# A change to a kernel

A Trainium2 kernel in raw Bass. Each change is traced through the code before it is run; then its result is given, and at the end why.

## The inputs

From the reference program:

~~~python
kernel_name = 'mk_flamingo_gated_d4_seqx_r8_5a6b1c'
~~~

The reference program's inputs, by name, type and shape:

~~~text
x: float32 [8, 56, 256]
ctx_2048: float32 [8, 1500, 256]
mask_BxS2_ik0: int32 [8, 1500]
mask_BxS2_bf1: bool [8, 1500]
g_xattn: float32 [4]
g_ffn: float32 [4]
L0_xattn_Wq: float32 [256, 256]
L0_xattn_bq: float32 [256]
L0_xattn_Wk: float32 [256, 256]
L0_xattn_bk: float32 [256]
L0_xattn_Wv: float32 [256, 256]
L0_xattn_bv: float32 [256]
L0_xattn_Wo: float32 [256, 256]
L0_xattn_bo: float32 [256]
L0_xattn_ln_gamma: float32 [256]
L0_xattn_ln_beta: float32 [256]
L0_xattn_residual_scale: float32 []
L0_ffn_w_gate_router: float32 [8, 256]
L0_ffn_w_gate_proj: float32 [8, 96, 256]
L0_ffn_w_up_proj: float32 [8, 96, 256]
L0_ffn_w_down_proj: float32 [8, 256, 96]
L1_xattn_Wq: float32 [256, 256]
L1_xattn_Wk: float32 [256, 64]
L1_xattn_Wv: float32 [256, 64]
L1_xattn_Wo: float32 [256, 256]
L1_ffn_gate_w: float32 [32, 256]
L1_ffn_Wg: float32 [32, 96, 256]
L1_ffn_Wu: float32 [32, 96, 256]
L1_ffn_Wd: float32 [32, 256, 96]
L2_xattn_Wq: float32 [256, 256]
L2_xattn_Wg: float32 [256, 256]
L2_xattn_bg: float32 [256]
L2_xattn_Wkv: float32 [512, 256]
L2_xattn_Wo: float32 [256, 256]
L2_ffn_W_router: float32 [256, 8]
L2_ffn_We_gate: float32 [8, 256, 176]
L2_ffn_We_up: float32 [8, 256, 176]
L2_ffn_We_down: float32 [8, 176, 256]
L2_ffn_Ws_gate: float32 [256, 352]
L2_ffn_Ws_up: float32 [256, 352]
L2_ffn_Ws_down: float32 [352, 256]
L3_xattn_Wq: float32 [256, 256]
L3_xattn_bq: float32 [256]
L3_xattn_Wkv: float32 [256, 512]
L3_xattn_bkv: float32 [512]
L3_xattn_Wp: float32 [256, 256]
L3_xattn_bp: float32 [256]
L3_ffn_wa: float32 [256, 16]
L3_ffn_rg: float32 [16, 256, 128]
L3_ffn_rgb: float32 [16, 128]
L3_ffn_rw1: float32 [16, 256, 128]
L3_ffn_rb1: float32 [16, 128]
L3_ffn_rw2: float32 [16, 128, 256]
L3_ffn_rb2: float32 [16, 256]
L3_ffn_sg: float32 [2, 256, 128]
L3_ffn_sgb: float32 [2, 128]
L3_ffn_sw1: float32 [2, 256, 128]
L3_ffn_sb1: float32 [2, 128]
L3_ffn_sw2: float32 [2, 128, 256]
L3_ffn_sb2: float32 [2, 256]
~~~

## The kernel

This version passes the check below. Parts that the changes do not touch are left out, as marked.

~~~python
import math
import numpy as np
import concourse.bass as bass
from concourse import mybir
from contextlib import ExitStack
FP32 = mybir.dt.float32
BF16 = mybir.dt.bfloat16
U32 = mybir.dt.uint32
I32 = mybir.dt.int32
U8 = mybir.dt.uint8
ALU = mybir.AluOpType
ACT = mybir.ActivationFunctionType
X_AXIS = mybir.AxisListType.X
XY_AXES = mybir.AxisListType.XY
B, S, D = 8, 56, 256
N_TOK = B * S
TT, NT = 112, 4
T = 1500
# ... lines 19 to 26 left out
class Stage:
# ... lines 28 to 33 left out
    def sem(self, name):
        self.semaphores.append(self.stack.enter_context(self.nc.semaphore(f"{self.name}_{name}")))
        return self.semaphores[-1]
    def sems(self, name, n):
        return [self.sem(f"{name}{k}") for k in range(n)]
# ... lines 39 to 59 left out
def in_order(engine, sem, start=0):
    count = [start]
    def link(instruction):
        count[0] += 1
        instruction.then_inc(sem, 1)
        engine.wait_ge(sem, count[0])
        return count[0]
    return link
# ... lines 68 to 92 left out
def norm_stage(P, k):
    nc = P.nc
    with Stage(nc, f"norm{k}") as st:
# ... lines 96 to 102 left out
        xn_ready, turned_done = st.sem("xn_ready"), st.sems("turned_done", KT)
        block = st.block()
        @block.vector
        def _(dve):
            link = in_order(dve, dve_step)
# ... lines 108 to 132 left out
def ffn_stage(P, k, E, n, F, routing, weight_e, biased=False):
    nc, dram = P.nc, P.dram
    with Stage(nc, f"ffn{k}") as st:
# ... lines 136 to 163 left out
        w_loaded, act_ready, gate_done = st.sems("w_loaded", 2), st.sems("act_ready", 2), st.sems("gate_done", 2)
        up_done, h_ready = st.sems("up_done", 2), st.sems("h_ready", 2)
        down_done, acc_done = st.sems("down_done", 2), st.sems("acc_done", 2)
# ... lines 167 to 221 left out
        def _(act):
# ... lines 223 to 225 left out
            elif routing == "sigmoid":
# ... lines 227 to 240 left out
        def _(dve):
            link = in_order(dve, dve_step)
# ... lines 243 to 253 left out
            else:
# ... lines 255 to 270 left out
                elif routing == "sigmoid":
# ... lines 272 to 330 left out
def xattn0_stage(P):
    nc, dram = P.nc, P.dram
    HH = 8
    with Stage(nc, "xa0") as st:
# ... lines 335 to 337 left out
        mask_i = st.sb("mask_i", [KP, B * KN], I32)
        keep = st.sb("keep", [KP, B * KN])
# ... lines 340 to 343 left out
        ctxT = [st.sb(f"ctxT{s}", [128, KT, T]) for s in range(2)]
        kT = [st.sb(f"kT{s}", [128, 2, T]) for s in range(2)]
# ... lines 346 to 351 left out
        num, den, rden, unit = (st.sb(n, [128, S]) for n in ("num", "den", "rden", "unit"))
# ... lines 353 to 359 left out
        loaded, ctx_loaded = st.sem("loaded"), st.sems("ctx_loaded", 2)
        q_done, q_ready = st.sem("q_done"), st.sem("q_ready")
        proj_done, proj_free = st.sems("proj_done", 2), st.sems("proj_free", 2)
        qblk_ready, att_done = st.sems("qblk_ready", 2), st.sems("att_done", 2)
        score_done, clip_done = st.sems("score_done", 3), st.sems("clip_done", 3)
        exp_done, pv_done, acc_done = st.sems("exp_done", 3), st.sems("pv_done", 3), st.sems("acc_done", 3)
        den_done, taken = st.sem("den_done"), st.sems("taken", 2)
        dve_step, scale_ready = st.sem("dve_step"), st.sems("scale_ready", 2)
# ... lines 368 to 376 left out
        def _(sp):
# ... lines 378 to 382 left out
            with sp.Fori(0, B // 2) as i:
# ... lines 384 to 388 left out
        def _(pe):
# ... lines 390 to 396 left out
            with pe.Fori(0, B // 2) as i:
                for s in range(2):
# ... lines 399 to 414 left out
                    def weigh(m):
# ... lines 416 to 431 left out
                    for m in range(M):
# ... lines 433 to 437 left out
                        if m >= 2:
                            weigh(m - 2)
                        if m == KN + 4:
                            total(0)
                    weigh(M - 2)
                    weigh(M - 1)
                    total(1)
            pe.wait_ge(taken[1], B + 1)
# ... lines 446 to 451 left out
        def _(pool):
            nc.gpsimd.memset(zeros[:], 0.0).then_inc(zeros_ready, 1)
            pool.wait_ge(zeros_ready, 1)
            with pool.Fori(0, B // 2) as i:
# ... lines 456 to 478 left out
        def _(act):
# ... lines 480 to 483 left out
            with act.Fori(0, B // 2) as i:
# ... lines 485 to 504 left out
        def _(dve):
            link = in_order(dve, dve_step)
# ... lines 507 to 509 left out
            with dve.Fori(0, B // 2) as i:
                for s in range(2):
# ... lines 512 to 520 left out
                    def take(h):
# ... lines 522 to 534 left out
                        done(nc.vector.tensor_reduce(den[:], den_m[:].rearrange("p a q -> p q a"), X_AXIS, ALU.add))
                        done(nc.vector.tensor_reduce(num[:], num_m[:].rearrange("p a q -> p q a"), X_AXIS, ALU.add))
                        done(nc.vector.reciprocal(rden[:], den[:]))
                        done(nc.vector.tensor_tensor(unit[:], den[:], rden[:], ALU.mult))
# ... lines 539 to 550 left out
            link = in_order(dve, dve_step, 2 + 9 * 2 * B)
# ... lines 552 to 568 left out
def xattn1_stage(P):
    nc, dram = P.nc, P.dram
    G, HG, GD = 4, 4, 64
    R, NR = 128, 7
    KA = GD + 3
    with Stage(nc, "xa1") as st:
# ... lines 575 to 579 left out
        ctxT = [st.sb(f"ctxT{s}", [128, KT, T]) for s in range(2)]
        kA = [st.sb(f"kA{s}", [KA, T]) for s in range(2)]
        v = [st.sb(f"v{s}", [KP, KN, GD]) for s in range(2)]
        qA = [st.sb(f"qA{s}", [KA, G, HG, S]) for s in range(2)]
        keep = [st.sb(f"keep{s}", [GD + 1, T], U8) for s in range(2)]
        probs = [st.sb(f"probs{r}", [R, T]) for r in range(2)]
        probsT = [st.sb(f"probsT{r}", [KP, KN, R]) for r in range(2)]
        negmax, den, rden = st.sb("negmax", [R, NR]), st.sb("den", [R, NR]), st.sb("rden", [R, NR])
        num_m = st.sb("num_m", [GD, G, HG, S])
        score_ps = st.ps("score", [128, 3, 512])
        turn_ps = [st.ps(f"turn{r}", [128, 512]) for r in range(2)]
        pv_ps = st.ps("pv", [GD, 1024])
        proj_ps = st.ps("proj", [128, 512])
        loaded, ctx_loaded, keep_loaded = st.sem("loaded"), st.sems("ctx_loaded", 2), st.sems("keep_loaded", 2)
        q_done, q_ready = st.sem("q_done"), st.sem("q_ready")
        proj_done, proj_free = st.sem("proj_done"), st.sem("proj_free")
        qA_ready, mask_ready, pv_done = st.sems("qA_ready", 2), st.sems("mask_ready", 2), st.sems("pv_done", 2)
        score_done, max_done, exp_done, norm_done = (st.sem("score_done"), st.sem("max_done"), st.sem("exp_done"),
                                                     st.sem("norm_done"))
        turn_done, turn_free = st.sems("turn_done", 2), st.sems("turn_free", 2)
# ... lines 600 to 607 left out
        def _(sp):
# ... lines 609 to 615 left out
            with sp.Fori(0, B // 2) as i:
# ... lines 617 to 622 left out
        def _(pe):
# ... lines 624 to 632 left out
            with pe.Fori(0, B // 2) as i:
# ... lines 634 to 685 left out
            pe.wait_ge(taken, B + 1)
# ... lines 687 to 692 left out
        def _(pool):
            with pool.Fori(0, B // 2) as i:
# ... lines 695 to 703 left out
        def _(act):
# ... lines 705 to 707 left out
            with act.Fori(0, B // 2) as i:
                for s in range(2):
# ... lines 710 to 723 left out
                    for r in range(NR):
                        act.wait_ge(max_done, NR * b + r + 1)
                        nc.scalar.activation(probs[r % 2][:], score_ps[:, :, 0:KC], ACT.Exp, bias=negmax[:, r:r + 1],
                                             accum_out=den[:, r:r + 1]).then_inc(exp_done, 1)
# ... lines 728 to 731 left out
        def _(dve):
# ... lines 733 to 740 left out
            with dve.Fori(0, B // 2) as i:
                for s in range(2):
# ... lines 743 to 747 left out
                    for r in range(NR):
# ... lines 749 to 755 left out
                        nc.vector.reciprocal(rden[:, r:r + 1], den[:, r:r + 1]).then_inc(dve_step, 1)
# ... lines 757 to 772 left out
def xattn2_stage(P):
    nc, dram = P.nc, P.dram
    with Stage(nc, "xa2") as st:
# ... lines 776 to 781 left out
        ctxT = [st.sb(f"ctxT{s}", [128, KT, T]) for s in range(2)]
# ... lines 783 to 791 left out
        loaded, ctx_loaded = st.sem("loaded"), st.sems("ctx_loaded", 2)
        q_done, q_low, q_exp, gate_done, gate_ready = (st.sem("q_done"), st.sem("q_low"), st.sem("q_exp"),
                                                       st.sem("gate_done"), st.sem("gate_ready"))
        kv_done, low_done, relu_done, exp_done = (st.sems(n, RING) for n in ("kv_done", "low_done", "relu_done", "exp_done"))
        fk_done, used = st.sems("fk_done", RING), st.sems("used", RING)
        v_done = st.sems("v_done", RING)
        sum_done, sum_read, out_done, out_read = st.sems("sum_done", 2), st.sem("sum_read"), st.sem("out_done"), st.sem("out_read")
# ... lines 799 to 804 left out
        def _(sp):
# ... lines 806 to 809 left out
            with sp.Fori(0, B // 2) as i:
# ... lines 811 to 815 left out
        def _(pe):
# ... lines 817 to 825 left out
            with pe.Fori(0, B // 2) as i:
# ... lines 827 to 860 left out
            pe.wait_ge(out_read, B + 1)
# ... lines 862 to 867 left out
        def _(act):
# ... lines 869 to 875 left out
            with act.Fori(0, B // 2) as i:
# ... lines 877 to 886 left out
        def _(dve):
# ... lines 888 to 898 left out
            with dve.Fori(0, B // 2) as i:
# ... lines 900 to 937 left out
def xattn3_stage(P):
    nc = P.nc
    P.kT_dram = nc.dram_tensor("k_parts", (3, D, B, T), BF16).ap()
    P.qT_dram = nc.dram_tensor("q_parts", (3, D, N_TOK), BF16).ap()
    with Stage(nc, "xa3") as keep:
        values = keep.sb("values", [128, B * KN * D])
        P.v32 = values[0:KP].rearrange("p (n d) -> p n d", d=D)
        halves = values[0:KP].bitcast(BF16).rearrange("p (a n) -> p a n", a=4)
        P.v8 = values[0:KP].bitcast(BF16)[:, 0:B * KN * D].rearrange("p (n d) -> p n d", d=D)
# ... lines 947 to 955 left out
def xattn3_keys(P):
    nc, dram = P.nc, P.dram
    KE = KP + 1
    with Stage(nc, "xa3k") as st:
        wkv, bkv = st.sb("wkv", [128, KT, 2 * D]), st.sb("bkv", [128, 2 * D])
        ident16 = st.sb("ident16", [128, 128], BF16)
        ctxT = [st.sb(f"ctxT{s}", [128, KT, T]) for s in range(2)]
# ... lines 963 to 967 left out
        turned = [st.sb(f"turned{h}", [128, T], BF16) for h in range(2)]
# ... lines 969 to 971 left out
        turn_ps = [st.ps(f"turn{h}", [128, 2, 1024], BF16) for h in range(2)]
        loaded, ctx_loaded, ident_ready = st.sem("loaded"), st.sems("ctx_loaded", 2), st.sem("ident_ready")
        kv_done, kv_read = st.sems("kv_done", RING), st.sems("kv_read", RING)
        dve_step, ints_ready, khat_done = st.sem("dve_step"), st.sem("ints_ready"), st.sem("khat_done")
        part_done, rest_done = st.sems("part_done", 3), st.sems("rest_done", 2)
        turn_done, copied, stored = st.sems("turn_done", 2), st.sems("copied", 2), st.sems("stored", 2)
# ... lines 978 to 983 left out
        def steps(engine, batch):
            with engine.Fori(0, B // 2 - 1) as i:
                for s in range(2):
                    batch(2 * i + s, s, 2)
            batch(B - 2, 0, 1)
            batch(B - 1, 1, 0)
        @block.sync
        def _(sp):
# ... lines 992 to 1003 left out
            with sp.Fori(0, B // 2 - 1) as i:
# ... lines 1005 to 1008 left out
            for b in range(B - 2, B):
                store(b)
            for h in range(2):
                sp.wait_ge(stored[h], 16 * 3 * B + 1)
        @block.tensor
        def _(pe):
# ... lines 1015 to 1022 left out
            def turn(b, x):
# ... lines 1024 to 1030 left out
            def batch(b, s, more):
                turns = {5: 0, 9: 1, 11: 2}
                for n in range(KN):
                    if n + RING < KN:
                        if more:
                            project(b + 1, 1 - s, n + RING)
                    elif more == 2:
                        project(b + 2, s, n + RING - KN)
                    if n in turns:
                        turn(b, turns[n])
# ... lines 1041 to 1048 left out
        def _(pool):
# ... lines 1050 to 1052 left out
            def batch(b, s, more):
                pool.wait_ge(part_done[1], b + 1)
                nc.gpsimd.tensor_tensor(kb[s][:], kb[s][:], part[1][:], ALU.subtract).then_inc(rest_done[1], 1)
                if more:
                    khat(b + 1, 1 - s)
            khat(0, 0)
            steps(pool, batch)
        @block.scalar
        def _(act):
            def batch(b, s, more):
                for x, source in enumerate((khat_done, rest_done[0], rest_done[1])):
                    act.wait_ge(source, b + 1)
                    nc.scalar.activation(part[x][:], kb[s][:], ACT.Copy).then_inc(part_done[x], 1)
                    for h in range(2):
                        act.wait_ge(turn_done[h], 3 * b + x + 1)
                        act.wait_ge(stored[h], 16 * (3 * b + x) + 1)
                        nc.scalar.activation(turned[h][:].rearrange("p (a n t) -> p a n t", a=2, n=6),
                                             turn_ps[h][:, :, 0:6 * KE].rearrange("p a (n t) -> p a n t", t=KE)[:, :, :, 0:KP], ACT.Copy)\
                            .then_inc(copied[h], 1)
            steps(act, batch)
        @block.vector
        def _(dve):
            def read(b, s, n):
                dve.wait_ge(kv_done[n % RING], RU * b + n // RING + 1)
                nc.vector.tensor_tensor(kb[s][:, n, :], kv_ps[n % RING][0:KP, 0:D], bkv[0:KP, 0:D], ALU.add)
                nc.vector.tensor_tensor(P.v32[:, bass.ds(b * KN + n, 1), :].rearrange("p o d -> p (o d)"),
                                        kv_ps[n % RING][0:KP, D:2 * D], bkv[0:KP, D:2 * D], ALU.add)\
                    .then_inc(kv_read[n % RING], 1)
            def quantise(b, s, after_another):
                dve.wait_ge(kv_read[RING - 1], RU * b + RU + 1)
                count = [0]
                def done(ins):
                    count[0] += 1
                    ins.then_inc(dve_step, 1)
                    dve.wait_ge(dve_step, 6 * b + count[0] + 1)
                done(nc.vector.tensor_reduce(scale[s][:].rearrange("p n h -> p (n h)"), by_head(kb[s][:]), X_AXIS, ALU.max,
                                             apply_absolute_value=True))
                done(nc.vector.tensor_scalar(scale[s][:], scale[s][:], 1.0 / 127.0, 1e-8, ALU.mult, ALU.max))
                done(nc.vector.reciprocal(inv[s][:], scale[s][:]))
                if after_another:
                    dve.wait_ge(khat_done, b)
                done(nc.vector.tensor_tensor(by_head(ints[:]), by_head(kb[s][:]), wide(inv[s][:]), ALU.mult))
                nc.vector.tensor_scalar(ints[:], ints[:], ROUND, -ROUND, ALU.add, ALU.add).then_inc(ints_ready, 1)
                largest(b, done)
            def largest(b, done):
                done(nc.vector.tensor_reduce(vmax_b[:], P.v32[:, bass.ds(b * KN, KN), :].rearrange("p n d -> p d n"), X_AXIS, ALU.max,
                                             apply_absolute_value=True))
                done(nc.vector.tensor_tensor(P.vmax[:], P.vmax[:], vmax_b[:], ALU.max))
            def batch(b, s, more):
                if more:
                    dve.wait_ge(part_done[2], b + 1)
                for n in range(KN):
                    if more:
                        read(b + 1, 1 - s, n)
                    if n == 7:
                        dve.wait_ge(part_done[0], b + 1)
                        nc.vector.tensor_tensor(kb[s][:], kb[s][:], part[0][:], ALU.subtract).then_inc(rest_done[0], 1)
                if more:
                    quantise(b + 1, 1 - s, True)
            dve.wait_ge(loaded, 32)
            nc.vector.tensor_copy(ident16[:], P.ident[:]).then_inc(ident_ready, 1)
            nc.vector.memset(P.vmax[:], 0.0).then_inc(dve_step, 1)
            for n in range(KN):
                read(0, 0, n)
            quantise(0, 0, False)
            steps(dve, batch)
def xattn3_values_queries(P):
    nc, dram = P.nc, P.dram
    with Stage(nc, "xa3q") as st:
        wq, bq = st.sb("wq", [128, KT, D]), st.sb("bq", [128, D])
        vscaled = [st.sb(f"vscaled{r}", [KP, KN, D]) for r in range(2)]
        vinv, vdiag = st.sb("vinv", [128, 2]), st.sb("vdiag", [128, 2, 128])
        vinv_row = st.sb("vinv_row", [KP, D])
        q, qi, = st.sb("q", [TT, NT, D]), st.sb("qi", [TT, NT, D])
        scale, inv = st.sb("scale", [TT, NT, H]), st.sb("inv", [TT, NT, H])
        part = [st.sb(f"part{x}", [TT, NT, D], BF16) for x in range(3)]
        ident16 = st.sb("ident16", [128, 128], BF16)
        partT = st.sb("partT", [128, 3, 2, N_TOK], BF16)
        q_ps = st.ps("q_ps", [128, NT, D])
        vt_ps, row_ps = st.ps("vt", [128, 512]), st.ps("row", [128, 512])
        turn_ps = [st.ps(f"turn{r}", [128, 1024], BF16) for r in range(2)]
        loaded, q_done, vt_done = st.sem("loaded"), st.sem("q_done"), st.sem("vt_done")
# ... lines 1135 to 1141 stand in the diff
                if b > first:
                    engine.wait_ge(rounded_v[r], b - first)
                engine.tensor_tensor(vscaled[r][:], P.v32[:, b * KN:(b + 1) * KN, :],
                                     vinv_row[:].unsqueeze(1).broadcast_to([KP, KN, D]), ALU.mult).then_inc(scaled_v[r], 1)
                engine.wait_ge(scaled_v[r], b - first + 1)
                if r:
                    engine.wait_ge(scaled_v[0], b // 2 + 1)
                engine.tensor_scalar(P.v8[:, b * KN:(b + 1) * KN, :], vscaled[r][:], ROUND, -ROUND, ALU.add, ALU.add).then_inc(rounded_v[r], 1)
        @block.sync
        def _(sp):
            sp.dma_start(wq[:], dram["x3_wq"].rearrange("(c p) n -> p c n", p=128)).then_inc(loaded, 16)
            sp.dma_start(bq[:], dram["x3_bq"]).then_inc(loaded, 16)
            for x in range(3):
                sp.wait_ge(copied, 2 * x + 2)
                sp.dma_start(P.qT_dram[x].rearrange("(h p) t -> p h t", p=128), partT[:, x]).then_inc(stored, 16)
            sp.wait_ge(stored, 48)
        @block.tensor
        def _(pe):
            load_wait(pe, loaded, 2)
            for j in range(NT):
                for c in range(KT):
                    last = nc.tensor.matmul(q_ps[0:TT, j, :], P.xnT[:, c, j * TT:(j + 1) * TT], wq[:, c, :],
                                            start=(c == 0), stop=(c == KT - 1))
            last.then_inc(q_done, 1)
            pe.wait_ge(parts_done, 1)
            for x in range(3):
                for h in range(2):
                    k = 2 * x + h
                    if k >= 2:
                        pe.wait_ge(copied, k - 1)
                    for j in range(NT):
                        last = nc.tensor.transpose(turn_ps[k % 2][:, j * TT:(j + 1) * TT], part[x][:, j, h * 128:(h + 1) * 128],
                                                   ident16[0:TT, 0:TT])
                    last.then_inc(turn_done, 1)
            for h in range(2):
                last = nc.tensor.transpose(vt_ps[:, h * KP:(h + 1) * KP], P.vmax[:, h * 128:(h + 1) * 128], P.ident[0:KP, 0:KP])
            last.then_inc(vt_done, 1)
            pe.wait_ge(diag_done, 1)
            for h in range(2):
                last = nc.tensor.matmul(row_ps[0:KP, h * 128:(h + 1) * 128], P.ones[:, 0:KP], vdiag[:, h, :], start=True, stop=True)
            last.then_inc(row_done, 1)
        @block.scalar
        def _(act):
            for k in range(6):
                act.wait_ge(turn_done, k + 1)
                nc.scalar.activation(partT[:, k // 2, k % 2, :], turn_ps[k % 2][:, 0:N_TOK], ACT.Copy).then_inc(copied, 1)
        @block.vector
        def _(dve):
            link = in_order(dve, dve_step)
            load_wait(dve, loaded, 2)
            nc.vector.tensor_copy(ident16[:], P.ident[:])
            dve.wait_ge(q_done, 1)
            link(nc.vector.tensor_tensor(q[:], q_ps[0:TT], bq[0:TT, :].unsqueeze(1).broadcast_to([TT, NT, D]), ALU.add))
            link(nc.vector.tensor_scalar(q[:], q[:], 0.25, None, ALU.mult))
            def groups(t):
                return t.rearrange("p j (h e) -> p (j h) e", e=HD)
            def wide(t):
                return t.rearrange("p j h -> p (j h)").unsqueeze(2).broadcast_to([TT, NT * H, HD])
            link(nc.vector.tensor_reduce(scale[:].rearrange("p j h -> p (j h)"), groups(q[:]), X_AXIS, ALU.max, apply_absolute_value=True))
            link(nc.vector.tensor_scalar(scale[:], scale[:], 1.0 / 127.0, 1e-8, ALU.mult, ALU.max))
            link(nc.vector.reciprocal(inv[:], scale[:]))
            link(nc.vector.tensor_tensor(groups(qi[:]), groups(q[:]), wide(inv[:]), ALU.mult))
            link(nc.vector.tensor_scalar(qi[:], qi[:], ROUND, -ROUND, ALU.add, ALU.add))
            link(nc.vector.tensor_tensor(groups(q[:]), groups(qi[:]), wide(scale[:]), ALU.mult))
            for x in range(2):
                link(nc.vector.tensor_copy(part[x][:], q[:]))
                link(nc.vector.tensor_tensor(q[:], q[:], part[x][:], ALU.subtract))
            nc.vector.tensor_copy(part[2][:], q[:]).then_inc(parts_done, 1)
            dve.wait_ge(vt_done, 1)
            link(nc.vector.tensor_reduce(P.v_scale[:], vt_ps[:, 0:2 * KP].rearrange("p (h t) -> p h t", h=2), X_AXIS, ALU.max))
            link(nc.vector.tensor_scalar(P.v_scale[:], P.v_scale[:], 1.0 / 127.0, 1e-8, ALU.mult, ALU.max))
            link(nc.vector.reciprocal(vinv[:], P.v_scale[:]))
            for h in range(2):
                last = nc.vector.tensor_scalar(vdiag[:, h, :], P.ident[:], vinv[:, h:h + 1], None, ALU.mult)
            last.then_inc(diag_done, 1)
            dve.wait_ge(row_done, 1)
            nc.vector.tensor_copy(vinv_row[:], row_ps[0:KP, 0:D]).then_inc(inv_ready, 1)
            dve.wait_ge(inv_ready, 1)
            quantise(nc.vector, 0, 0, VB)
        @block.gpsimd
        def _(pool):
            pool.wait_ge(inv_ready, 1)
            quantise(nc.gpsimd, 1, VB, B)
def attend_order(*streams):
    return [(name, k) for _, name, k in sorted((first + k * step, name, k) for name, count, first, step in streams for k in range(count))]
def xattn3_attend(P):
    nc, dram = P.nc, P.dram
    NK = B * KN
    CHUNK = 2 * KC
    NC = B * T // CHUNK
    NA = NT * NC
    NG = NK // 3
    PER_A, PER_G = NA // 2, NG // 2
    QUARTERS = 4
# ... lines 1236 to 1246 stand in the diff
        qB = [st.sb(f"qB{s}", [128, N_TOK], BF16) for s in range(2)]
        vpad = P.vpad
        zeros, ones16 = st.sb("zeros", [KP, N_TOK], BF16), st.sb("ones16", [KP, HD], BF16)
        ident16 = st.sb("ident16", [128, 128], BF16)
        e = [st.sb(f"e{r}", [KP, 3, N_TOK]) for r in range(2)]
        r8 = [st.sb(f"r8{r}", [KP, 3, N_TOK], BF16) for r in range(2)]
        negmax, esum = ([st.sb(f"{n}{s}", [TT, NT, NC]) for s in range(2)] for n in ("negmax", "esum"))
        diff, corr = st.sb("diff", [TT, NT, NC]), st.sb("corr", [TT, NT, NC])
        negm, m_rest = st.sb("negm", [TT, NT]), st.sb("m_rest", [TT, NT])
        m_parts = st.sb("m_parts", [TT, NT, MROWS], BF16)
        den, rden_h = st.sb("den", [TT, NT]), st.sb("rden_h", [TT, NT])
        ln255 = st.sb("ln255", [128, 1])
        first_ps = [st.ps(f"first{p}", [128, 2, 512]) for p in range(2)]
# ... lines 1260 to 1266 stand in the diff
        keys_scored, keys_exp = st.sem("keys_scored"), st.sem("keys_exp")
        split_done, mT_done, m_ready = st.sem("split_done"), st.sem("mT_done"), st.sem("m_ready")
        diff_done, corr_done = st.sem("diff_done"), st.sem("corr_done")
        round_done, pv_done = st.sems("round_done", 2), st.sems("pv_done", 2)
        dve_step, half_done, half_read = st.sem("dve_step"), st.sem("half_done"), st.sem("half_read")
        pool_step = st.sem("pool_step")
        st.start_at_one(first_summed, keys_exp, round_done, pv_done)
        block = st.block()
        @block.sync
        def _(sp):
            def load_queries(t, loaded, row):
                for g in range(6):
                    sp.dma_start(t[g * HD:(g + 1) * HD, :], P.qT_dram[Q_PART[g], bass.ds(row, HD), :]).then_inc(loaded, 16)
            def load_keys(s, quarter, row):
                b0, nb = quarter * B // QUARTERS, B // QUARTERS
                for g in range(6):
                    sp.dma_start(kS[s][g * HD:(g + 1) * HD, b0 * T:(b0 + nb) * T].rearrange("p (b t) -> p b t", b=nb),
                                 P.kT_dram[K_PART[g], bass.ds(row, HD), b0:b0 + nb, :]).then_inc(k_loaded[s][quarter], 16)
            for s in range(2):
                load_queries(qA[s], qA_loaded[s], s * HD)
                for quarter in range(QUARTERS):
                    load_keys(s, quarter, s * HD)
                load_queries(qB[s], qB_loaded[s], s * HD)
            with sp.Fori(0, H // 2 - 1) as i:
                for s in range(2):
                    h = 2 * i + s
                    sp.wait_ge(first_scored[1], PER_A * h + PER_A)
                    load_queries(qA[s], qA_loaded[s], (h + 2) * HD)
                    for quarter in range(QUARTERS):
                        sp.wait_ge(keys_scored, NG * h + GQ * (quarter + 1))
                        load_keys(s, quarter, (h + 2) * HD)
                    load_queries(qB[s], qB_loaded[s], (h + 2) * HD)
        @block.gpsimd
# ... lines 1300 to 1305 stand in the diff
            for s in range(2):
                nc.gpsimd.tensor_tensor(vpad[s][:, :, s * HD:(s + 1) * HD], P.v8[:, :, s * HD:(s + 1) * HD], ones_wide, ALU.mult)\
                    .then_inc(vpad_ready[s], 1)
            with pool.Fori(0, H // 2 - 1) as i:
                for s in range(2):
                    h = 2 * i + s
                    pool.wait_ge(pv_done[1], PER_G * h + PER_G + 1)
                    nc.gpsimd.tensor_tensor(vpad[s][:, :, bass.ds(i % 4 * (2 * HD) + s * HD, HD)], P.v8[:, :, 0:HD], P.v8[:, :, 0:HD],
                                            ALU.subtract).then_inc(pool_step, 1)
                    pool.wait_ge(pool_step, 3 + h + 1)
                    nc.gpsimd.tensor_tensor(vpad[s][:, :, bass.ds((i + 1) % 4 * (2 * HD) + s * HD, HD)], P.v8[:, :, bass.ds((h + 2) * HD, HD)],
                                            ones_wide, ALU.mult).then_inc(vpad_ready[s], 1)
        @block.tensor
        def _(pe):
            def first(h, s, hs, a):
                p, c, j = a % 2, a // NT, a % NT
                if a == 0:
                    pe.wait_ge(qA_loaded[s], 96 * hs + 96)
                if a % (NA // QUARTERS) == 0:
                    pe.wait_ge(k_loaded[s][a // (NA // QUARTERS)], 96 * hs + 96)
                pe.wait_ge(first_summed[p], PER_A * h + a // 2 + 1)
                for k in range(2):
                    t0 = c * CHUNK + k * KC
                    last = nc.tensor.matmul(first_ps[p][0:TT, k, 0:KC], qA[s][:, j * TT:(j + 1) * TT],
                                            kS[s][:, t0:t0 + KC], start=True, stop=True)
                last.then_inc(first_scored[p], 1)
            def turn(h):
                pe.wait_ge(split_done, h + 1)
                pe.wait_ge(keys_exp, NG * h + 1)
                for j in range(NT):
                    last = nc.tensor.transpose(mT_ps[:, j * TT:(j + 1) * TT], m_parts[:, j, :], ident16[0:TT, 0:TT])
                last.then_inc(mT_done, 1)
            def keys(h, s, hs, g):
                if g == 0:
                    pe.wait_ge(m_ready, h + 1)
                    pe.wait_ge(qB_loaded[s], 96 * hs + 96)
                pe.wait_ge(keys_exp, NG * h + g + 1)
                for k in range(3):
                    t0 = (3 * g + k) * KP
                    last = nc.tensor.matmul(keys_ps[0:KP, k, 0:N_TOK], kS[s][:, t0:t0 + KP], qB[s][:], start=True, stop=True)
                last.then_inc(keys_scored, 1)
            def weigh(h, s, hs, g):
                if g == 0:
                    pe.wait_ge(vpad_ready[s], hs + 1)
                pe.wait_ge(round_done[g % 2], PER_G * h + g // 2 + 2)
                for k in range(3):
                    last = nc.tensor.matmul(out_ps[:, 0:N_TOK], vpad[s][:, 3 * g + k, :], r8[g % 2][:, k, :],
                                            start=False, stop=False, skip_group_check=True)
                last.then_inc(pv_done[g % 2], 1)
            def head(i, s, more=2):
# ... lines 1356 to 1365 stand in the diff
                        keys(h, s, i, k + 2)
                    elif what == "keys" and more:
                        keys(*following, k + 2 - NG)
# ... lines 1369 to 1382 stand in the diff
                nc.tensor.matmul(out_ps[:, 0:N_TOK], zeros[:, 0:128], zeros[:], start=True, stop=False, skip_group_check=True)
                with pe.Fori(4 * half, 4 + 3 * half) as i:
                    for s in range(2):
                        head(i, s)
                if half:
                    head(H // 2 - 1, 0, more=1)
                    head(H // 2 - 1, 1, more=0)
                nc.tensor.matmul(out_ps[:, 0:N_TOK], zeros[:, 0:128], zeros[:], start=False, stop=True, skip_group_check=True)\
                    .then_inc(half_done, 1)
        @block.scalar
        def _(act):
            def first(h, s, a):
                p, c, j = a % 2, a // NT, a % NT
                act.wait_ge(max_done, NA * h + a + 1)
                nc.scalar.activation(first_ps[p][0:TT, :, 0:KC], first_ps[p][0:TT, :, 0:KC], ACT.Exp,
                                     bias=negmax[s][:, j, c:c + 1], accum_out=esum[s][:, j, c:c + 1]).then_inc(first_summed[p], 1)
            def rows(h, s):
                act.wait_ge(mT_done, h + 1)
                nc.scalar.activation(qB[s][QROWS:QROWS + MROWS, :], mT_ps[:, 0:N_TOK], ACT.Copy).then_inc(m_ready, 1)
            def correction(h):
                act.wait_ge(diff_done, h + 1)
                nc.scalar.activation(corr[:], diff[:], ACT.Exp).then_inc(corr_done, 1)
            def exponential(h, g):
                act.wait_ge(keys_scored, NG * h + g + 1)
                act.wait_ge(round_done[g % 2], PER_G * h + g // 2 + 1)
                nc.scalar.activation(e[g % 2][:], keys_ps[0:KP, :, 0:N_TOK], ACT.Exp, bias=ln255[0:KP, :]).then_inc(keys_exp, 1)
            def head(i, s, more=2):
                h = 2 * i + s
                for what, k in attend_order(*ACT_ORDER):
                    if what == "exp":
                        exponential(h, k)
                    elif what == "first" and k + AHEAD < NA and more:
                        first(h + 1, 1 - s, k + AHEAD)
                    elif what == "first" and k + AHEAD >= NA and more == 2:
                        first(h + 2, s, k + AHEAD - NA)
                    elif what == "rows" and more:
                        rows(h + 1, 1 - s)
                    elif what == "corr" and more:
                        correction(h + 1)
            act.wait_ge(prep, 1)
            for a in range(NA):
                first(0, 0, a)
            for a in range(AHEAD):
                first(1, 1, a)
                if a == 0:
                    rows(0, 0)
                    correction(0)
            for half in range(2):
                with act.Fori(4 * half, 4 + 3 * half) as i:
                    for s in range(2):
                        head(i, s)
                if half:
                    head(H // 2 - 1, 0, more=1)
                    head(H // 2 - 1, 1, more=0)
        @block.vector
        def _(dve):
            def first(h, s, a):
                p, c, j = a % 2, a // NT, a % NT
                dve.wait_ge(first_scored[p], PER_A * h + a // 2 + 1)
                nc.vector.tensor_reduce(negmax[s][:, j, c:c + 1], first_ps[p][0:TT, :, 0:KC], XY_AXES, ALU.max, negate=True)\
                    .then_inc(max_done, 1)
            def split(h, s):
                steps = [0]
                def done(ins):
                    steps[0] += 1
                    ins.then_inc(dve_step, 1)
                    dve.wait_ge(dve_step, 8 * h + steps[0])
                dve.wait_ge(max_done, NA * h + NA)
                done(nc.vector.tensor_reduce(negm[:], negmax[s][:], X_AXIS, ALU.min))
                done(nc.vector.tensor_copy(m_parts[:, :, 0], negm[:]))
                done(nc.vector.tensor_tensor(m_rest[:], negm[:], m_parts[:, :, 0], ALU.subtract))
                done(nc.vector.tensor_copy(m_parts[:, :, 1], m_rest[:]))
                done(nc.vector.tensor_tensor(m_rest[:], m_rest[:], m_parts[:, :, 1], ALU.subtract))
                nc.vector.tensor_copy(m_parts[:, :, 2], m_rest[:]).then_inc(split_done, 1)
                nc.vector.tensor_tensor(diff[:], negm[:].unsqueeze(2).broadcast_to([TT, NT, NC]), negmax[s][:], ALU.subtract)\
                    .then_inc(diff_done, 1)
            def denominators(h, s):
                steps = [5]
                def done(ins):
                    steps[0] += 1
                    ins.then_inc(dve_step, 1)
                    dve.wait_ge(dve_step, 8 * h + steps[0])
                dve.wait_ge(corr_done, h + 1)
                done(nc.vector.tensor_tensor(corr[:], corr[:], esum[s][:], ALU.mult))
                done(nc.vector.tensor_reduce(den[:], corr[:], X_AXIS, ALU.add))
                done(nc.vector.reciprocal(rden_h[:], den[:]))
                nc.vector.tensor_scalar(P.rden[:, :, bass.ds(h, 1)].rearrange("p j o -> p (j o)"), rden_h[:], 1.0 / 255.0, None, ALU.mult)
            def rounded(h, g):
                dve.wait_ge(keys_exp, NG * h + g + 2)
                dve.wait_ge(pv_done[g % 2], PER_G * h + g // 2 + 1)
                nc.vector.tensor_scalar(r8[g % 2][:], e[g % 2][:], ROUND, -ROUND, ALU.add, ALU.add).then_inc(round_done[g % 2], 1)
            def head(i, s, more=2):
                h = 2 * i + s
                for what, k in attend_order(*DVE_ORDER):
                    if what == "round":
                        rounded(h, k)
                    elif what == "first" and k + AHEAD < NA and more:
                        first(h + 1, 1 - s, k + AHEAD)
                    elif what == "first" and k + AHEAD >= NA and more == 2:
                        first(h + 2, s, k + AHEAD - NA)
                    elif what == "split" and more:
# ... lines 1484 to 1491 stand in the diff
            nc.vector.memset(ln255[:], math.log(255.0))
            nc.vector.tensor_copy(ident16[:], P.ident[:]).then_inc(prep, 1)
            for a in range(NA):
                first(0, 0, a)
            split(0, 0)
            for a in range(AHEAD):
                first(1, 1, a)
            denominators(0, 0)
            for half in range(2):
                with dve.Fori(4 * half, 4 + 3 * half) as i:
                    for s in range(2):
                        head(i, s)
                if half:
                    head(H // 2 - 1, 0, more=1)
                    head(H // 2 - 1, 1, more=0)
                dve.wait_ge(half_done, half + 1)
                nc.vector.tensor_scalar(P.oT[:, half, :], out_ps[:, 0:N_TOK], P.v_scale[:, half:half + 1], None, ALU.mult).then_inc(half_read, 1)
def xattn3_out(P):
    nc, dram = P.nc, P.dram
    with Stage(nc, "xa3o") as st:
        wp, bp = st.sb("wp", [128, 2, D]), st.sb("bp", [128, D])
        wide = st.sb("wide", [TT, NT, D])
        delta = st.sb("delta", [TT, NT, D])
        turn_ps = [st.ps(f"turn{h}", [128, 512]) for h in range(2)]
        o_ps = st.ps("o", [128, NT, D])
        loaded, wide_done, turn_done, oT_ready, o_done = (
            st.sem(n) for n in ("loaded", "wide_done", "turn_done", "oT_ready", "o_done"))
        dve_step = st.sem("dve_step")
        block = st.block()
        @block.sync
        def _(sp):
            sp.dma_start(wp[:], dram["x3_wp"].rearrange("(c p) n -> p c n", p=128)).then_inc(loaded, 16)
            sp.dma_start(bp[:], dram["x3_bp"]).then_inc(loaded, 16)
        @block.tensor
        def _(pe):
            pe.wait_ge(wide_done, 1)
            for h in range(2):
                for j in range(NT):
                    last = nc.tensor.transpose(turn_ps[h][:, j * TT:(j + 1) * TT], wide[:, j, h * 128:(h + 1) * 128],
                                               P.ident[0:TT, 0:TT])
                last.then_inc(turn_done, 1)
            load_wait(pe, loaded, 2)
            pe.wait_ge(oT_ready, 2)
            for j in range(NT):
                for h in range(2):
                    last = nc.tensor.matmul(o_ps[0:TT, j, :], P.oT[:, h, j * TT:(j + 1) * TT], wp[:, h, :],
                                            start=(h == 0), stop=(h == 1))
            last.then_inc(o_done, 1)
        @block.vector
        def _(dve):
            link = in_order(dve, dve_step)
            nc.vector.tensor_copy(wide[:].rearrange("p j (h e) -> p (j h) e", e=HD),
                                  P.rden[:].rearrange("p j h -> p (j h)").unsqueeze(2).broadcast_to([TT, NT * H, HD])).then_inc(wide_done, 1)
            for h in range(2):
                dve.wait_ge(turn_done, h + 1)
                nc.vector.tensor_tensor(P.oT[:, h, :], P.oT[:, h, :], turn_ps[h][:, 0:N_TOK], ALU.mult).then_inc(oT_ready, 1)
            dve.wait_ge(o_done, 1)
            link(nc.vector.tensor_tensor(delta[:], o_ps[0:TT], bp[0:TT, :].unsqueeze(1).broadcast_to([TT, NT, D]), ALU.add))
            nc.vector.scalar_tensor_tensor(P.x[:], delta[:], P.gates[0:TT, 3:4], P.x[:], ALU.mult, ALU.add)
def finish_stage(P):
    with Stage(P.nc, "finish") as st:
        stored = st.sem("stored")
        block = st.block()
        @block.sync
        def _(sp):
            sp.dma_start(P.out.rearrange("(j p) d -> p j d", p=TT), P.x[:]).then_inc(stored, 16)
            sp.wait_ge(stored, 16)
def build_program(nc, dram, out):
    P = Program(nc, dram, out)
    with ExitStack() as stack:
        def sb(name, shape, dt=FP32):
            return stack.enter_context(nc.sbuf_tensor("s_" + name, shape, dt))
        P.x, P.xn = sb("x", [TT, NT, D]), sb("xn", [TT, NT, D])
        P.xnT = sb("xnT", [128, KT, N_TOK])
        P.ident, P.ones = sb("ident", [128, 128]), sb("ones", [128, 128])
        P.head_mask, P.iota = sb("head_mask", [128, 8]), sb("iota", [128, 32])
        P.gates = sb("gates", [128, 9])
        setup_stage(P)
        stages = [
# ... lines 1571 to 1586 left out
def laid_out(i):
# ... lines 1588 to 1590 left out
    def rows(a):
        return np.broadcast_to(a, (128, a.size))
    def halves(a):
        return a.reshape(2, 128).T
# ... lines 1595 to 1600 left out
    d["g_xattn"], d["g_ffn"] = rows(i["g_xattn"]), rows(i["g_ffn"])
    d["rs"] = rows(i["L0_xattn_residual_scale"].reshape(1))
    for n, s in (("wq", "Wq"), ("wk", "Wk"), ("wv", "Wv"), ("wo", "Wo")):
        d[f"x0_{n}"] = i[f"L0_xattn_{s}"].T
    d["x0_bq"], d["x0_bk"] = halves(i["L0_xattn_bq"]), halves(i["L0_xattn_bk"])
    for n, s in (("bv", "bv"), ("bo", "bo"), ("gamma", "ln_gamma"), ("beta", "ln_beta")):
        d[f"x0_{n}"] = rows(i[f"L0_xattn_{s}"])
    d["mask0"] = i["mask_BxS2_ik0"].reshape(B * KN, KP).T
# ... lines 1609 to 1613 left out
    d["f0_router"] = i["L0_ffn_w_gate_router"].T
    d["f0_w_in"] = gate_up(tr(i["L0_ffn_w_gate_proj"]), tr(i["L0_ffn_w_up_proj"]))
    d["f0_w_down"] = tr(i["L0_ffn_w_down_proj"])
    d["f1_router"] = i["L1_ffn_gate_w"].T
# ... lines 1618 to 1644 left out
    d["x1_k_rows"] = np.stack([np.arange(T, dtype=np.float32), np.ones(T, np.float32)])
    d["x2_wq"], d["x2_wg"], d["x2_wkv"], d["x2_wo"] = (i[f"L2_xattn_{s}"].T for s in ("Wq", "Wg", "Wkv", "Wo"))
# ... lines 1647 to 1650 left out
    d["x3_bq"], d["x3_bp"], d["x3_bkv"] = rows(i["L3_xattn_bq"]), rows(i["L3_xattn_bp"]), rows(i["L3_xattn_bkv"])
    return {k: A(v) for k, v in d.items()}
def kernel(**inputs):
# ... lines 1654 to 1661 left out
    return got.results[0]["out"].reshape(B, S, D)
~~~

## The check

Each version is built for the chip and then run in the instruction-level simulator with its race detector on. The run must end, and the outputs must be finite and agree with the reference within bounds. A version can fail by a data race, a semaphore race, a deadlock, NaN or inf, wrong values, a read of memory that it has not written, or a refusal by the build. The simulator fills memory that was never written with NaN and refuses most reads of bytes that still belong to an earlier tile. The race detector takes semaphore waits and drains, with what follows from them, as order. Queue order serves between TensorE's matmuls and transposes, except in the row-tile case below; on another engine it does not order a compute instruction's write after an earlier compute instruction's read, whatever the distance. It also counts as data races, when nothing orders them, two engines on one PSUM bank and 32-partition quadrant, reads included; two matmuls from different row tiles of one tiling mode into one bank and quadrant; and two Pool instructions in which different Q7 cores both read or both write the same 16 partitions, the cores being counted from each operand's start partition. A wait on an engine's compute instruction covers its earlier compute instructions. Most reads of SBUF or PSUM bytes last written under another tensor's name are refused, padding included.

## Change 1, to the kernel above

~~~diff
--- before.py
+++ after.py
@@ -1135,7 +1135,7 @@
         diag_done, row_done, dve_step, inv_ready = (st.sem(n) for n in ("diag_done", "row_done", "dve_step", "inv_ready"))
         scaled_v, rounded_v = st.sems("scaled_v", 2), st.sems("rounded_v", 2)
         parts_done, turn_done, copied, stored = st.sem("parts_done"), st.sem("turn_done"), st.sem("copied"), st.sem("stored")
-        VB = 6
+        VB = 7
         block = st.block()
         def quantise(engine, r, first, end):
             for b in range(first, end):
@@ -1236,11 +1236,11 @@
     GQ = NG // QUARTERS
     QROWS, MROWS = 6 * HD, 3
     K_PART, Q_PART = (0, 0, 0, 1, 1, 2), (0, 1, 2, 0, 1, 0)
-    AHEAD = 4
+    AHEAD, PE_AHEAD = 4, 7
     A_STEP = NG / NA
-    PE_ORDER = [("first", NA, -0.3, A_STEP), ("keys", NG, 1.55, 1.0), ("weigh", NG, 2.1, 1.0), ("turn", 1, 31.54, 1.0)]
-    ACT_ORDER = [("first", NA, 0.3, A_STEP), ("exp", NG, 0.0, 1.0), ("rows", 1, 31.7, 1.0), ("corr", 1, 30.1, 1.0)]
-    DVE_ORDER = [("first", NA, -0.8, A_STEP), ("round", NG, 0.85, 1.0), ("split", 1, 29.6, 1.0), ("den", 1, 31.3, 1.0)]
+    PE_ORDER = [("first", NA, 1.8, A_STEP), ("keys", NG, 1.55, 1.0), ("weigh", NG, 2.4, 1.0), ("turn", 1, 31.24, 1.0)]
+    ACT_ORDER = [("first", NA, 0.4, A_STEP), ("exp", NG, 0.0, 1.0), ("rows", 1, 31.7, 1.0), ("corr", 1, 30.1, 1.0)]
+    DVE_ORDER = [("first", NA, -0.5, A_STEP), ("round", NG, 0.85, 1.0), ("split", 1, 29.6, 1.0), ("den", 1, 31.6, 1.0)]
     with Stage(nc, "xa3a") as st:
         kS = [st.sb(f"kS{s}", [128, B * T], BF16) for s in range(2)]
         qA = [st.sb(f"qA{s}", [128, N_TOK], BF16) for s in range(2)]
@@ -1260,7 +1260,7 @@
         keys_ps = st.ps("keys", [128, 3, 512])
         out_ps = st.ps("out", [128, 512])
         mT_ps = keys_ps[QROWS:QROWS + MROWS, 0, :].bitcast(BF16)
-        prep, vpad_ready = st.sem("prep"), st.sems("vpad_ready", 2)
+        prep, ones_rows, vpad_ready = st.sem("prep"), st.sem("ones_rows"), st.sems("vpad_ready", 2)
         qA_loaded, qB_loaded = st.sems("qA_loaded", 2), st.sems("qB_loaded", 2)
         k_loaded = [st.sems(f"k_loaded{s}_", QUARTERS) for s in range(2)]
         first_scored, first_summed, max_done = st.sems("first_scored", 2), st.sems("first_summed", 2), st.sem("max_done")
@@ -1300,6 +1300,9 @@
         def _(pool):
             link = in_order(pool, pool_step)
             ones_wide = ones16[:].unsqueeze(1).broadcast_to([KP, NK, HD])
+            fill = in_order(pool, ones_rows)
+            fill(nc.gpsimd.memset(kS[0][QROWS:, B * T // 2:], 1.0))
+            fill(nc.gpsimd.memset(kS[1][QROWS:, :], 1.0))
             link(nc.gpsimd.memset(ones16[:], 1.0))
             for s in range(2):
                 link(nc.gpsimd.memset(vpad[s], 0.0))
@@ -1356,10 +1359,10 @@
                 h = 2 * i + s
                 following, then = (h + 1, 1 - s, i + s), (h + 2, s, i + 1)
                 for what, k in attend_order(*PE_ORDER):
-                    if what == "first" and k + AHEAD < NA and more:
-                        first(*following, k + AHEAD)
-                    elif what == "first" and k + AHEAD >= NA and more == 2:
-                        first(*then, k + AHEAD - NA)
+                    if what == "first" and k + PE_AHEAD < NA and more:
+                        first(*following, k + PE_AHEAD)
+                    elif what == "first" and k + PE_AHEAD >= NA and more == 2:
+                        first(*then, k + PE_AHEAD - NA)
                     elif what == "turn" and more:
                         turn(h + 1)
                     elif what == "keys" and k + 2 < NG:
@@ -1369,14 +1372,20 @@
                     elif what == "weigh":
                         weigh(h, s, i, k)
             pe.wait_ge(prep, 1)
+            pe.wait_ge(ones_rows, 1)
             for a in range(NA):
                 first(0, 0, 0, a)
+            pe.wait_ge(ones_rows, 2)
             for a in range(AHEAD):
                 first(1, 1, 0, a)
                 if a == 1:
                     turn(0)
-            for g in range(2):
-                keys(0, 0, 0, g)
+            keys(0, 0, 0, 0)
+            for a in range(AHEAD, AHEAD + 2):
+                first(1, 1, 0, a)
+            keys(0, 0, 0, 1)
+            for a in range(AHEAD + 2, PE_AHEAD):
+                first(1, 1, 0, a)
             for half in range(2):
                 if half:
                     pe.wait_ge(half_read, 1)
@@ -1484,8 +1493,8 @@
                         split(h + 1, 1 - s)
                     elif what == "den" and more:
                         denominators(h + 1, 1 - s)
+            nc.vector.memset(kS[0][QROWS:, :B * T // 2], 1.0)
             for s in range(2):
-                nc.vector.memset(kS[s][QROWS:, :], 1.0)
                 nc.vector.memset(qA[s][QROWS:, :], 0.0)
                 nc.vector.memset(qB[s][QROWS:, :], 0.0)
             nc.vector.memset(zeros[:], 0.0)
~~~

### Trace

1. The diff, hunk by hunk.
- `VB` goes from 6 to 7: it moves one batch of `quantise` from Pool to DVE (`vscaled`, `P.v32`, `P.v8`, `scaled_v`, `rounded_v`).
- `PE_AHEAD = 7` is added beside `AHEAD = 4`, and the three order tables get new offsets.
- A semaphore `ones_rows` is added.
- Pool gets two memsets: `kS[0][QROWS:, 6000:]` and `kS[1][QROWS:, :]`.
- PE `head` uses `PE_AHEAD` in its "first" items.
- The PE prologue gains two `ones_rows` waits, and interleaves `keys(0,..,0)`, `first(1,..)` 4-5, `keys(0,..,1)`, `first(1,..)` 6.
- The DVE memset of `kS` shrinks to `kS[0][QROWS:, :6000]`.

Constants: the code's shapes give KP=125, KN=12, KC=500, HD=16 and H=16. So NK=96, NG=32, NC=12, NA=48, PER_A=24, PER_G=16, GQ=8, A_STEP=2/3, QROWS=96.

2. `VB = 7`. `P.v8` is the first half of the bytes of `values`, so v8 block b lands on v32 block b//2. Does Pool's write of v8 block 7 hit v32 block 3 before DVE has read it? Pool runs only b=7 and waits `scaled_v[0]` at 7//2+1 = 4, which means DVE has read blocks 0 to 3. DVE's b=6 writes into v32 block 3, which it read at b=3 with a wait after it. Pool reads v32 block 7, which no v8 block covers. `engine.wait_ge(scaled_v[0], b // 2 + 1)` closes it.

3. Pool fills. `fill` increments `ones_rows` to 1 and then 2, and Pool waits after each. These waits also order the following `ones16` and `vpad` memsets, so the Q7 cores of different start partitions never overlap in time; the Trainium skill warns that consecutive Pool instructions are no barrier, and here there is a wait. The columns are disjoint from DVE's `:6000`, and the rows 96-127 are disjoint from the DMA rows 0-95. `pool_step` still counts 3 before the loop, since `fill` uses its own semaphore.

Readers: `first(0,..)` comes after `prep` 1 and `ones_rows` 1, which cover both halves of `kS[0]`. `first(1,..)` comes after `ones_rows` 2. Every written byte has a waited writer. A bf16 memset of SBUF on Pool is an operation the skill lists.

4. PE prologue against the waits. `first(h,a)` needs `first_summed[a%2] >= 24h + a//2 + 1` with a start of 1, that is, ACT's `first(h,a-2)` must be done.
- `first(1,4)` and `first(1,5)` need ACT `first(1,2)` and `(1,3)`, both in ACT's prologue.
- `keys(0,1)` needs `keys_exp` 2, that is `exp(0,0)`, ACT's first item in head 0, fed by `keys(0,0)`.
- `first(1,6)` needs ACT `first(1,4)`: ACT head 0, k=0 at 0.4. It needs DVE `first(1,4)`, DVE head 0, k=0 at -0.5, which needs PE `first(1,4)`, already issued.

The prologue gets through, but it shows the new property: PE's seventh item ahead needs DVE and ACT to be one item into the following head.

5. A middle head. Positions: PE keys k+2 at 1.55+k, first k at 1.8+2k/3, weigh at 2.4+k; ACT exp at k, first at 0.4+2k/3; DVE first at -0.5+2k/3, round at 0.85+k.
- PE first k needs ACT first k+1 (1.07+2k/3), which is earlier.
- DVE first k needs PE first k-3 (-0.2+2k/3), later by 0.3. With PE shifted by 0.4 it fits: keys at 1.15+k still follow exp k+1 at k+1, and weigh at 2.0+k follows round.

The steady state has no cycle.

6. The end of a head. `turn` at 31.24 needs exp 31 at ACT 31. Before exp 31 ACT has firsts to k=45, which need PE k=42 at 29.8, before `turn`. `rows` at 31.7 needs `turn`, and ACT k=46, which needs PE k=43 at 30.47. `keys(h+1,0)` at 31.55 needs `rows`, which needs nothing later from PE. So this passes too.

PE k=47 at 33.13 is `first(h+2, 6)`, as 47+7-48 = 6. It needs ACT `first(h+2,4)`. ACT and DVE in head h stop at `first(h+2, 47+4-48)` = `first(h+2,3)`. So index 4 is item k=0 of head h+1 on both engines. In an unbroken run of heads that is reachable: DVE first finishes round 31 and den, which need weigh 29 at 31.4 and corr, and then issues it.

7. Is anything placed between heads on ACT or DVE? The loops are split in two: `for half in range(2):` with `Fori(4 * half, 4 + 3 * half)`, so half 0 runs i=0..3 and ends at h=7. On DVE the `Fori` is followed by `dve.wait_ge(half_done, half + 1)`. On PE `half_done` is incremented only by the closing `nc.tensor.matmul(out_ps..., stop=True...).then_inc(half_done, 1)`, after the whole of head 7.

Head 7 on PE (i=3, s=1, `more=2`):
- k=45: `first(9,..,4)` needs ACT (9,2). Done in head 7.
- k=46: `first(9,..,5)` needs ACT (9,3). Done at ACT k=47.
- k=47: `first(9,..,6)` waits `first_summed[0] >= 24*9 + 3 + 1 = 220`. The start is 1; heads 0 to 8 give 216, and (9,0) and (9,2) give 2: total 219. The 220th is ACT `first(9,4)`.

ACT has no half wait, so it enters head 8, and at `first(9,4)` waits `max_done >= 48*9+5`. DVE issues `first(9,4)` only as k=0 of head 8, which stands after `dve.wait_ge(half_done, 1)`. PE sits in `first(9,6)` before the matmul that raises `half_done`.

PE waits on ACT, ACT on DVE, DVE on PE: a closed cycle.

8. Could another producer break it? `first_summed` is incremented only in ACT's `first`, `max_done` only in DVE's `first`, `half_done` only by the closing matmul. With the old lead of 4, PE's last `first` item was `first(9,3)`, needing ACT (9,1), inside head 7; hence the halves then met without a cycle.

9. Remaining places. `first(h+2,0..6)` stays below a=12, so it touches quarter 0 only, whose load waits for `keys_scored` NG*h+8; the `k_loaded` wait stands at a=0. The last heads issue no item past head 15. Nothing faulty here.

10. Weighing. The fills, the `VB` shift and the steady order all close on printed waits. The cycle at the boundary between the halves does not depend on timing: it is met on every schedule at the end of head 7, before any output is written. The forecast is a hang there, with PE, ACT and DVE waiting on one another.

Verdict before the run: it deadlocks (chance of passing: 3 in 100).

### Result

The version deadlocked.

~~~text
DeadlockException: Deadlock detected!
simulate(): machine quiescent with 18 timeline(s) still parked — deadlock:
  Core 0: PE waits for ACT, ACT waits for DVE, DVE waits for PE.
  The program has branches, so an instruction said to be still to come may never run.
  Core 0: PE is stuck at I-8693 (Matmult, kernel.py:1332): xa3a_first_summed0 (Sem234) is 219 and must be >= 220. ACT I-11445 (Activation, kernel.py:1406) would add 1, but ACT is stuck at it; 69 more instructions w
~~~

## Trying a fix

Step 7 found it: `xa3a_first_summed0` at 219, needing 220, is `first(9,6)` in head 7. The message's end is cut. A repair must keep that item behind `half_done`; starting it in head 8 does so, with the steady spacing kept.

~~~diff
--- before.py
+++ after.py
@@ -1237,7 +1237,7 @@
     QROWS, MROWS = 6 * HD, 3
     K_PART, Q_PART = (0, 0, 0, 1, 1, 2), (0, 1, 2, 0, 1, 0)
-    AHEAD, PE_AHEAD = 4, 7
+    AHEAD, PE_AHEAD = 4, 6
     A_STEP = NG / NA
-    PE_ORDER = [("first", NA, 1.8, A_STEP), ("keys", NG, 1.55, 1.0), ("weigh", NG, 2.4, 1.0), ("turn", 1, 31.24, 1.0)]
+    PE_ORDER = [("first", NA, 1.8 - A_STEP, A_STEP), ("keys", NG, 1.55, 1.0), ("weigh", NG, 2.4, 1.0), ("turn", 1, 31.24, 1.0)]
     ACT_ORDER = [("first", NA, 0.4, A_STEP), ("exp", NG, 0.0, 1.0), ("rows", 1, 31.7, 1.0), ("corr", 1, 30.1, 1.0)]
     DVE_ORDER = [("first", NA, -0.5, A_STEP), ("round", NG, 0.85, 1.0), ("split", 1, 29.6, 1.0), ("den", 1, 31.6, 1.0)]
~~~

The last `first` item of head 7 is now `first(9,5)`, which needs only ACT `first(9,3)` from the same head, so it no longer keeps the closing matmul from raising `half_done`. Subtracting `A_STEP` leaves each other tile at its old position; index 6 opens the next head, after weigh 31. DVE needs it before round 0, and ACT `first` 4 needs nothing later from PE, so no new cycle appears. The risk is a race hidden behind the hang, in the Pool fills or the second half. Chance of passing: 88 in 100.

The patched version passed the check.

The run confirms that the hang is gone and shows no race or second fault; the patched version was not run on a chip. The patch cures the fault and gives up index 6 going ahead of weigh 31 of the head before; the prologue loop `range(AHEAD + 2, PE_AHEAD)` is now empty. "A repair must keep that item behind `half_done`" is too strong: placing DVE's wait after its `first(9,4)` would also open the cycle. No hunk was tested alone.

## Why change 1 failed

A wait can end only if its increment does not itself depend on what stands behind the wait, and an engine stopped at a wait issues nothing that stands after it. Before the change, a lead of 4 kept PE's last `first` item of a head within what ACT and DVE finish in that head.

A chip would hang too (not run): the Trainium skill's debugging page lists an unsatisfiable set of semaphore waits as a hang's cause, and the counts come from the code.

The trace in hindsight. Steps 4, 6 and 7 decided it and hold. Step 4 found the underlying property and step 6 carried it to the head's end. The result agrees with step 7's reading that a DVE wait stands between the halves, though the message does not name that wait. The values of H, HD, KP, KN and KC in step 1 rest partly on left-out definitions; the message's counts agree with them. The fault-free closings in steps 2, 3 and 9 are not contradicted by the result, and the patched version keeps those lines.

To carry over. When one engine's lead in a software pipeline is lengthened, trace its last prefetched items at each place where another engine waits for the first engine's block to end: no item that must run before the block's end may depend, directly or through a third engine, on work that stands after that wait. Work that a third engine does in its next block is allowed when it does not depend on the waiting engine's later work: `keys(8,..,1)` in head 7 needs ACT's `exp(8,0)` in head 8, and closes no cycle.
